# Attention phase: softmax sums ahead of the last value product, and RMS, store and bank-read steps rescheduled to match

A Trainium2 kernel in raw Bass, reviewed for correctness before it was run.

## The reference

~~~python
import numpy as np
import jax
import jax.numpy as jnp
def _softmax(x, axis=-1):
    return jax.nn.softmax(x, axis=axis)
def _gelu(x):
    return jax.nn.gelu(x, approximate=True)
def _silu(x):
    return jax.nn.silu(x)
def _sigmoid(x):
    return jax.nn.sigmoid(x)
def _layernorm(x, axis=-1, eps=1e-05):
    m = jnp.mean(x, axis=axis, keepdims=True)
    v = jnp.var(x, axis=axis, keepdims=True)
    return (x - m) / jnp.sqrt(v + eps)
def _scatter_add(tgt, idx, src, axis=0):
    return tgt.at[idx].add(src)
def _segment_sum(src, seg, n):
    return jax.ops.segment_sum(src, seg, n)
kernel_name = 'mk_decoder_postln_d1_seqx_r4_195c32'
def setup_inputs(seed: int=0):
    np.random.seed(seed)
    _w = jnp.asarray
    def _rec_inputs():
        import jax
        import jax.numpy as jnp
        _rk = jax.random.key(seed)
        x = 7.22e-05 + 1 * jax.random.normal(jax.random.fold_in(_rk, 1), (4, 512, 512), jnp.float32)
        _lenS = 512 - jax.random.randint(jax.random.fold_in(_rk, 7), (4,), 0, max(1, 512 // 4) + 1, jnp.int32)
        _lenS2 = 512 - jax.random.randint(jax.random.fold_in(_rk, 8), (4,), 0, max(1, 512 // 4) + 1, jnp.int32)
        _ctx_1024P = jax.random.normal(jax.random.fold_in(_rk, 11), (4, 16, 256), jnp.float32)
        _ctx_1024c = jax.random.dirichlet(jax.random.fold_in(_rk, 511), 0.3 * jnp.ones((16,), jnp.float32), (4, 512))
        _ctx_1024t = jnp.einsum('bsk,bkd->bsd', _ctx_1024c, _ctx_1024P)
        _ctx_1024t = _ctx_1024t * jax.lax.rsqrt(jnp.mean(jnp.square(_ctx_1024t)) + 1e-12) * 0.953939
        ctx_1024 = -0.000673644 + 1.00013 * (_ctx_1024t + 0.3 * jax.random.normal(jax.random.fold_in(_rk, 611), (4, 512, 256), jnp.float32))
        return (x, ctx_1024)
    x, ctx_1024 = _rec_inputs()
    def _L0_attn_setup():
        import jax, jax.numpy as jnp
        import numpy as np
        import math
        B, S, E, H = (2, 512, 512, 16)
        HD = E // H // 2
        DEPTH = 12
        LAMBDA_INIT = 0.8 - 0.6 * math.exp(-0.3 * DEPTH)
        EPS = 1e-05
        def _rope_interleaved(x, cos, sin):
            xe, xo = (x[..., 0::2], x[..., 1::2])
            c = cos[None, :, None, :]
            s = sin[None, :, None, :]
            oe = xe * c - xo * s
            oo = xe * s + xo * c
            return jnp.stack([oe, oo], axis=-1).reshape(x.shape)
        key = jax.random.key(seed)
        ks = jax.random.split(key, 10)
        sc = 0.02
        return {'x': jax.random.normal(ks[0], (B, S, E), jnp.float32), 'Wq': jax.random.normal(ks[1], (E, E), jnp.float32) * sc, 'Wk': jax.random.normal(ks[2], (E, E), jnp.float32) * sc, 'Wv': jax.random.normal(ks[3], (E, E), jnp.float32) * sc, 'Wo': jax.random.normal(ks[4], (E, E), jnp.float32) * sc, 'lambda_q1': jax.random.normal(ks[5], (HD,), jnp.float32) * 0.1, 'lambda_k1': jax.random.normal(ks[6], (HD,), jnp.float32) * 0.1, 'lambda_q2': jax.random.normal(ks[7], (HD,), jnp.float32) * 0.1, 'lambda_k2': jax.random.normal(ks[8], (HD,), jnp.float32) * 0.1, 'gamma': jnp.ones((2 * HD,), jnp.float32)}
    _L0_attn_all = _L0_attn_setup()
    _L0_attn_in = {k: v for k, v in _L0_attn_all.items() if k in ('Wq', 'Wk', 'Wv', 'Wo', 'lambda_q1', 'lambda_k1', 'lambda_q2', 'lambda_k2', 'gamma')}
    del _L0_attn_all
    def _L0_xattn_setup():
        import jax, jax.numpy as jnp
        import numpy as np
        B, S1, S2, DCA = (2, 512, 256, 16)
        QDIM, KDIM, H = (512, 256, 16)
        HD = QDIM // H
        SCALE = HD ** (-0.5)
        EPS = 1e-06
        DCA_WEIGHT = 1.0
        def _ln(t, w, b):
            m = jnp.mean(t, axis=-1, keepdims=True)
            v = jnp.var(t, axis=-1, keepdims=True)
            return (t - m) * jax.lax.rsqrt(v + EPS) * w + b
        def _attn(q, k, v):
            s = jnp.einsum('bhqd,bhkd->bhqk', q, k) * SCALE
            p = jax.nn.softmax(s, axis=-1)
            return jnp.einsum('bhqk,bhkd->bhqd', p, v)
        key = jax.random.key(seed)
        ks = jax.random.split(key, 8)
        w = lambda k, shape: jax.random.normal(k, shape, jnp.float32) * 0.02
        return {'x': jax.random.normal(ks[0], (B, S1, QDIM), jnp.float32), 'y': jax.random.normal(ks[1], (B, S2 + DCA, KDIM), jnp.float32), 'Wq': w(ks[2], (QDIM, QDIM)), 'bq': jnp.zeros((QDIM,), jnp.float32), 'Wk': w(ks[3], (KDIM, QDIM)), 'bk': jnp.zeros((QDIM,), jnp.float32), 'Wv': w(ks[4], (KDIM, QDIM)), 'bv': jnp.zeros((QDIM,), jnp.float32), 'Wkv_dca': w(ks[5], (KDIM, 2 * QDIM)), 'bkv_dca': jnp.zeros((2 * QDIM,), jnp.float32), 'qn_w': jnp.ones((HD,), jnp.float32), 'qn_b': jnp.zeros((HD,), jnp.float32), 'kn_w': jnp.ones((HD,), jnp.float32), 'kn_b': jnp.zeros((HD,), jnp.float32), 'kn_dca_w': jnp.ones((HD,), jnp.float32), 'kn_dca_b': jnp.zeros((HD,), jnp.float32), 'Wo': w(ks[6], (QDIM, QDIM)), 'bo': jnp.zeros((QDIM,), jnp.float32)}
    _L0_xattn_all = _L0_xattn_setup()
    _L0_xattn_in = {k: v for k, v in _L0_xattn_all.items() if k in ('Wq', 'bq', 'Wk', 'bk', 'Wv', 'bv', 'Wkv_dca', 'bkv_dca', 'qn_w', 'qn_b', 'kn_w', 'kn_b', 'kn_dca_w', 'kn_dca_b', 'Wo', 'bo')}
    del _L0_xattn_all
    def _L0_ffn_setup():
        import jax, jax.numpy as jnp
        import numpy as np
        DIM = 512
        HID = 1408
        ZERO_POINT = 128.0
        def _qlinear(x, wq, scale):
            W = (wq.astype(jnp.float32) - ZERO_POINT) * scale[:, None]
            return jnp.einsum('bsd,hd->bsh', x, W)
        key = jax.random.key(seed)
        ks = jax.random.split(key, 7)
        B, S = (4, 512)
        sg = jax.random.uniform(ks[1], (HID,)) * (0.02 / np.sqrt(DIM)) + 0.0001
        su = jax.random.uniform(ks[3], (HID,)) * (0.02 / np.sqrt(DIM)) + 0.0001
        sd = jax.random.uniform(ks[5], (DIM,)) * (0.02 / np.sqrt(HID)) + 0.0001
        return {'x': jax.random.normal(ks[0], (B, S, DIM), dtype=jnp.float32), 'wq_gate': jax.random.randint(ks[2], (HID, DIM), 0, 64, dtype=jnp.int32), 's_gate': sg, 'wq_up': jax.random.randint(ks[4], (HID, DIM), 0, 64, dtype=jnp.int32), 's_up': su, 'wq_down': jax.random.randint(ks[6], (DIM, HID), 0, 64, dtype=jnp.int32), 's_down': sd}
    _L0_ffn_all = _L0_ffn_setup()
    _L0_ffn_in = {k: v for k, v in _L0_ffn_all.items() if k in ('wq_gate', 's_gate', 'wq_up', 's_up', 'wq_down', 's_down')}
    del _L0_ffn_all
    return {'x': x, 'ctx_1024': ctx_1024, 'L0_attn_Wq': _L0_attn_in['Wq'], 'L0_attn_Wk': _L0_attn_in['Wk'], 'L0_attn_Wv': _L0_attn_in['Wv'], 'L0_attn_Wo': _L0_attn_in['Wo'], 'L0_attn_lambda_q1': _L0_attn_in['lambda_q1'], 'L0_attn_lambda_k1': _L0_attn_in['lambda_k1'], 'L0_attn_lambda_q2': _L0_attn_in['lambda_q2'], 'L0_attn_lambda_k2': _L0_attn_in['lambda_k2'], 'L0_attn_gamma': _L0_attn_in['gamma'], 'L0_xattn_Wq': _L0_xattn_in['Wq'], 'L0_xattn_bq': _L0_xattn_in['bq'], 'L0_xattn_Wk': _L0_xattn_in['Wk'], 'L0_xattn_bk': _L0_xattn_in['bk'], 'L0_xattn_Wv': _L0_xattn_in['Wv'], 'L0_xattn_bv': _L0_xattn_in['bv'], 'L0_xattn_Wkv_dca': _L0_xattn_in['Wkv_dca'], 'L0_xattn_bkv_dca': _L0_xattn_in['bkv_dca'], 'L0_xattn_qn_w': _L0_xattn_in['qn_w'], 'L0_xattn_qn_b': _L0_xattn_in['qn_b'], 'L0_xattn_kn_w': _L0_xattn_in['kn_w'], 'L0_xattn_kn_b': _L0_xattn_in['kn_b'], 'L0_xattn_kn_dca_w': _L0_xattn_in['kn_dca_w'], 'L0_xattn_kn_dca_b': _L0_xattn_in['kn_dca_b'], 'L0_xattn_Wo': _L0_xattn_in['Wo'], 'L0_xattn_bo': _L0_xattn_in['bo'], 'L0_ffn_wq_gate': _L0_ffn_in['wq_gate'], 'L0_ffn_s_gate': _L0_ffn_in['s_gate'], 'L0_ffn_wq_up': _L0_ffn_in['wq_up'], 'L0_ffn_s_up': _L0_ffn_in['s_up'], 'L0_ffn_wq_down': _L0_ffn_in['wq_down'], 'L0_ffn_s_down': _L0_ffn_in['s_down']}
def reference(x, ctx_1024, L0_attn_Wq, L0_attn_Wk, L0_attn_Wv, L0_attn_Wo, L0_attn_lambda_q1, L0_attn_lambda_k1, L0_attn_lambda_q2, L0_attn_lambda_k2, L0_attn_gamma, L0_xattn_Wq, L0_xattn_bq, L0_xattn_Wk, L0_xattn_bk, L0_xattn_Wv, L0_xattn_bv, L0_xattn_Wkv_dca, L0_xattn_bkv_dca, L0_xattn_qn_w, L0_xattn_qn_b, L0_xattn_kn_w, L0_xattn_kn_b, L0_xattn_kn_dca_w, L0_xattn_kn_dca_b, L0_xattn_Wo, L0_xattn_bo, L0_ffn_wq_gate, L0_ffn_s_gate, L0_ffn_wq_up, L0_ffn_s_up, L0_ffn_wq_down, L0_ffn_s_down):
    import jax
    import jax.numpy as jnp
    def _L0_attn_ref(x, Wq, Wk, Wv, Wo, lambda_q1, lambda_k1, lambda_q2, lambda_k2, gamma):
        import jax, jax.numpy as jnp
        import numpy as np
        import math
        B, S, E, H = (2, 512, 512, 16)
        HD = E // H // 2
        DEPTH = 12
        LAMBDA_INIT = 0.8 - 0.6 * math.exp(-0.3 * DEPTH)
        EPS = 1e-05
        def _rope_interleaved(x, cos, sin):
            xe, xo = (x[..., 0::2], x[..., 1::2])
            c = cos[None, :, None, :]
            s = sin[None, :, None, :]
            oe = xe * c - xo * s
            oo = xe * s + xo * c
            return jnp.stack([oe, oo], axis=-1).reshape(x.shape)
        b, t, _ = x.shape
        angle = 1.0 / 2500 ** jnp.linspace(0.0, 1.0, HD // 2, dtype=jnp.float32)
        freqs = jnp.arange(t, dtype=jnp.float32)[:, None] * angle
        cos, sin = (jnp.cos(freqs), jnp.sin(freqs))
        q = (x @ Wq.T).reshape(b, t, 2 * H, HD)
        k = (x @ Wk.T).reshape(b, t, 2 * H, HD)
        v = (x @ Wv.T).reshape(b, t, H, 2 * HD)
        q = _rope_interleaved(q, cos, sin)
        k = _rope_interleaved(k, cos, sin)
        q = q.reshape(b, t, H, 2, HD)
        k = k.reshape(b, t, H, 2, HD)
        q1, q2 = (q[:, :, :, 0], q[:, :, :, 1])
        k1, k2 = (k[:, :, :, 0], k[:, :, :, 1])
        scale = HD ** (-0.5)
        s1 = jnp.einsum('bthd,bshd->bhts', q1, k1) * scale
        p1 = jax.nn.softmax(s1, axis=-1)
        o1 = jnp.einsum('bhts,bshd->bthd', p1, v)
        s2 = jnp.einsum('bthd,bshd->bhts', q2, k2) * scale
        p2 = jax.nn.softmax(s2, axis=-1)
        o2 = jnp.einsum('bhts,bshd->bthd', p2, v)
        lam1 = jnp.exp(jnp.sum(lambda_q1 * lambda_k1))
        lam2 = jnp.exp(jnp.sum(lambda_q2 * lambda_k2))
        lam = lam1 - lam2 + LAMBDA_INIT
        attn = o1 - lam * o2
        rms = jax.lax.rsqrt(jnp.mean(attn * attn, axis=-1, keepdims=True) + EPS)
        attn = attn * rms * gamma
        attn = attn * (1.0 - LAMBDA_INIT)
        attn = attn.reshape(b, t, H * 2 * HD)
        return attn @ Wo.T
    def _L0_xattn_ref(x, y, Wq, bq, Wk, bk, Wv, bv, Wkv_dca, bkv_dca, qn_w, qn_b, kn_w, kn_b, kn_dca_w, kn_dca_b, Wo, bo):
        import jax, jax.numpy as jnp
        import numpy as np
        B, S1, S2, DCA = (2, 512, 256, 16)
        QDIM, KDIM, H = (512, 256, 16)
        HD = QDIM // H
        SCALE = HD ** (-0.5)
        EPS = 1e-06
        DCA_WEIGHT = 1.0
        def _ln(t, w, b):
            m = jnp.mean(t, axis=-1, keepdims=True)
            v = jnp.var(t, axis=-1, keepdims=True)
            return (t - m) * jax.lax.rsqrt(v + EPS) * w + b
        def _attn(q, k, v):
            s = jnp.einsum('bhqd,bhkd->bhqk', q, k) * SCALE
            p = jax.nn.softmax(s, axis=-1)
            return jnp.einsum('bhqk,bhkd->bhqd', p, v)
        b, s1, _ = x.shape
        y_dca = y[:, -DCA:, :]
        y_main = y[:, :-DCA, :]
        kv_dca = (y_dca @ Wkv_dca + bkv_dca).reshape(b, DCA, 2, H, HD)
        k_dca = _ln(kv_dca[:, :, 0], kn_dca_w, kn_dca_b)
        v_dca = kv_dca[:, :, 1]
        s2 = y_main.shape[1]
        q = _ln((x @ Wq + bq).reshape(b, s1, H, HD), qn_w, qn_b)
        kv = jnp.concatenate([y_main @ Wk + bk, y_main @ Wv + bv], axis=-1)
        kv = kv.reshape(b, s2, H, 2 * HD)
        k = _ln(kv[..., :HD], kn_w, kn_b)
        v = kv[..., HD:]
        qT = q.transpose(0, 2, 1, 3)
        ctx = _attn(qT, k.transpose(0, 2, 1, 3), v.transpose(0, 2, 1, 3))
        ctx = ctx.transpose(0, 2, 1, 3).reshape(b, s1, QDIM)
        ctx_dca = _attn(qT, k_dca.transpose(0, 2, 1, 3), v_dca.transpose(0, 2, 1, 3))
        ctx_dca = ctx_dca.transpose(0, 2, 1, 3).reshape(b, s1, QDIM)
        ctx = ctx + DCA_WEIGHT * ctx_dca
        return ctx @ Wo + bo
    def _L0_ffn_ref(x, wq_gate, s_gate, wq_up, s_up, wq_down, s_down):
        import jax, jax.numpy as jnp
        import numpy as np
        DIM = 512
        HID = 1408
        ZERO_POINT = 128.0
        def _qlinear(x, wq, scale):
            W = (wq.astype(jnp.float32) - ZERO_POINT) * scale[:, None]
            return jnp.einsum('bsd,hd->bsh', x, W)
        gate = _qlinear(x, wq_gate, s_gate)
        gate = jax.nn.silu(gate)
        up = _qlinear(x, wq_up, s_up)
        return _qlinear(gate * up, wq_down, s_down)
    x = _layernorm(x + _L0_attn_ref(x, L0_attn_Wq, L0_attn_Wk, L0_attn_Wv, L0_attn_Wo, L0_attn_lambda_q1, L0_attn_lambda_k1, L0_attn_lambda_q2, L0_attn_lambda_k2, L0_attn_gamma), axis=-1)
    x = _layernorm(x + _L0_xattn_ref(x, ctx_1024, L0_xattn_Wq, L0_xattn_bq, L0_xattn_Wk, L0_xattn_bk, L0_xattn_Wv, L0_xattn_bv, L0_xattn_Wkv_dca, L0_xattn_bkv_dca, L0_xattn_qn_w, L0_xattn_qn_b, L0_xattn_kn_w, L0_xattn_kn_b, L0_xattn_kn_dca_w, L0_xattn_kn_dca_b, L0_xattn_Wo, L0_xattn_bo), axis=-1)
    x = _layernorm(x + _L0_ffn_ref(x, L0_ffn_wq_gate, L0_ffn_s_gate, L0_ffn_wq_up, L0_ffn_s_up, L0_ffn_wq_down, L0_ffn_s_down), axis=-1)
    return x
_drawn_inputs = setup_inputs
def setup_inputs(seed=0):
    import zlib
    import numpy as np
    out = dict(_drawn_inputs(seed))
    spreads = {'L0_attn_gamma': (1.0, 0.6),
     'L0_xattn_bq': (0.0, 0.705),
     'L0_xattn_bk': (0.0, 0.1),
     'L0_xattn_bv': (0.0, 0.1),
     'L0_xattn_bkv_dca': (0.0, 0.1),
     'L0_xattn_qn_w': (1.0, 0.6),
     'L0_xattn_qn_b': (0.0, 0.8),
     'L0_xattn_kn_w': (1.0, 0.6),
     'L0_xattn_kn_b': (0.0, 2.0),
     'L0_xattn_kn_dca_w': (1.0, 0.6),
     'L0_xattn_kn_dca_b': (0.0, 2.0),
     'L0_xattn_bo': (0.0, 0.1)}
    factors = {'L0_attn_lambda_q1': 24.563,
     'L0_attn_lambda_q2': 200.0,
     'L0_attn_lambda_k2': 8.0,
     'L0_ffn_s_gate': 5.975,
     'L0_ffn_s_up': 6.724,
     'L0_ffn_s_down': 3.033}
    for name, (base, spread) in spreads.items():
        noise = np.random.default_rng([zlib.crc32(name.encode()), seed]).standard_normal(out[name].shape)
        drawn = base * np.exp(spread * noise) if base else spread * noise
        out[name] = jnp.asarray(drawn.astype(out[name].dtype))
    for name, factor in factors.items():
        out[name] = (out[name] * factor).astype(out[name].dtype)
    return out
~~~

## The kernel before

This version passed the check below.

Parts that the change does not touch are left out, as marked.

~~~python
from contextlib import ExitStack
import concourse.bass as bass
from concourse import mybir
F32 = mybir.dt.float32
F32R = mybir.dt.float32r
I32 = mybir.dt.int32
ALU = mybir.AluOpType
ACT = mybir.ActivationFunctionType
AX_X = mybir.AxisListType.X
ENGINES = [mybir.EngineType.SP, mybir.EngineType.DVE, mybir.EngineType.Activation,
           mybir.EngineType.Pool, mybir.EngineType.PE]
P = 128
B, S, E = 4, 512, 512
H, HW = 16, 32
HD = HW // 2
PAIRS = HD // 2
CD, DCA = 256, 16
MAIN = S - DCA
HID = 1408
TT = S // P
EC = E // P
CC = CD // P
FC = HID // P
G = P // HW
ZERO_POINT = 128.0
LAMBDA_INIT = 0.8 - 0.6 * 2.718281828459045 ** (-0.3 * 12)
RMS_EPS, LN_EPS, HEAD_EPS = 1e-05, 1e-05, 1e-06
BATCHES = 2
LOOP_SEMS = 180
DMA = 16
LN_AND_EXP = "natural_log_exp_and_others"
def loop_over_batch(nc, ctx, names, build, batches=1):
    sems = {n: ctx.enter_context(nc.semaphore(n, num=LOOP_SEMS + i)) for i, n in enumerate(names)}
# ... lines 34 to 37 left out
class Banks:
# ... lines 39 to 48 left out
    def round(self, key):
        return self.at[key] // len(self.tiles)
def three_products(pe, out, weights, moving, first, last):
    (w_hi, w_lo), (m_hi, m_lo) = weights, moving
    pe.matmul(out, w_hi, m_hi, start=first, stop=False)
    pe.matmul(out, w_hi, m_lo, start=False, stop=False)
    return pe.matmul(out, w_lo, m_hi, start=False, stop=last)
def split_weights(nc, ctx, name, sources, width, integers=False, centre=()):
    hi = ctx.enter_context(nc.sbuf_tensor(f"{name}_hi", [P, width * len(sources)], F32R))
    lo = ctx.enter_context(nc.sbuf_tensor(f"{name}_lo", [P, width * len(sources)], F32R))
    where = {}
    slots = 4
    with ExitStack() as inner:
        raw = inner.enter_context(nc.sbuf_tensor(f"{name}_raw", [P, slots, width], I32 if integers else F32))
        mean = inner.enter_context(nc.sbuf_tensor(f"{name}_mean", [P, slots, width // HW], F32))
        raw_in = [inner.enter_context(nc.semaphore(f"{name}_raw_in{n}")) for n in range(slots)]
        hi_done = inner.enter_context(nc.semaphore(f"{name}_hi_done"))
        lo_done = inner.enter_context(nc.semaphore(f"{name}_lo_done"))
        centred = inner.enter_context(nc.semaphore(f"{name}_centred"))
# ... lines 68 to 111 left out
def self_projections(nc, t, scratch):
    with ExitStack() as ctx:
        sources = [((m, k), t[m][k * P:(k + 1) * P, :]) for m in ("wq", "wk", "wv") for k in range(EC)]
        w = split_weights(nc, ctx, "w1", sources, E)
        sb = lambda n, shape, dt=F32: ctx.enter_context(nc.sbuf_tensor(n, shape, dt))
        trig = sb("trig", [P, 2, S])
        x_raw = sb("x_raw", [P, EC, S])
        x_hi, x_lo = sb("x_hi", [P, EC, S], F32R), sb("x_lo", [P, EC, S], F32R)
        products = sb("rope_products", [P, 2, 4, S])
        rotated = sb("rotated", [P, 2, 2 * S])
        parts = sb("parts", [P, 2, 2, 2 * S])
        v = sb("v_out", [P, TT, E])
        psum = [ctx.enter_context(nc.psum_tensor(f"ps1_{n}", [P, S], F32)) for n in range(8)]
        trig_in = ctx.enter_context(nc.semaphore("trig_in"))
# ... lines 126 to 137 left out
        def build(block, b, sems):
# ... lines 139 to 157 left out
            def _(act):
# ... lines 159 to 169 left out
                for n in range(TT):
                    act.wait_ge(bank.full(("v", n, 0)), bank.round(("v", n, 0)) + 1)
                    act.activation(v[:, n, :], bank.tile(("v", n, 0))[:, :], ACT.Copy).then_inc(sems["v_done"], 1)
# ... lines 173 to 175 left out
            def _(pool):
                for n in range(len(turns)):
                    pool.wait_ge(sems["products_ready"], n + 1)
                    if n >= 2:
                        pool.wait_ge(sems["hi_done"], n - 1)
                    pool.tensor_tensor(rotated[:, n % 2, 0:S], products[:, n % 2, 0, :], products[:, n % 2, 1, :],
                                       ALU.subtract)
                    pool.tensor_tensor(rotated[:, n % 2, S:2 * S], products[:, n % 2, 2, :],
                                       products[:, n % 2, 3, :], ALU.add).then_inc(sems["rotated_ready"], 1)
                    pool.wait_ge(sems["hi_done"], n + 1)
                    pool.wait_ge(sems["rotated_ready"], n + 1)
# ... lines 187 to 189 left out
            def _(dve):
# ... lines 191 to 195 left out
                for n, (m, j) in enumerate(turns):
# ... lines 197 to 200 left out
                    dve.tensor_tensor(products[:, n % 2, 0, :], bank.tile(even)[:, :], trig[:, 0, :], ALU.mult)
                    dve.tensor_tensor(products[:, n % 2, 2, :], bank.tile(even)[:, :], trig[:, 1, :],
                                      ALU.mult)
                    dve.wait_ge(bank.full(odd), bank.round(odd) + 1)
                    dve.tensor_tensor(products[:, n % 2, 1, :], bank.tile(odd)[:, :], trig[:, 1, :],
                                      ALU.mult)
                    dve.tensor_tensor(products[:, n % 2, 3, :], bank.tile(odd)[:, :], trig[:, 0, :],
                                      ALU.mult).then_inc(sems["products_ready"], 1)
            @block.tensor
            def _(pe):
                for i, key in enumerate(order):
# ... lines 212 to 214 left out
                    for k in range(EC):
# ... lines 216 to 219 left out
                        if m == "v":
                            xk = tuple(a[:, j * P:(j + 1) * P] for a in xk)
                            mm = three_products(pe, bank.tile(key)[:, :], xk, w["wv", k], k == 0, k == EC - 1)
                        else:
                            c = (2 * j + e) * P
                            wk = tuple(a[:, c:c + P] for a in w["w" + m, k])
                            mm = three_products(pe, bank.tile(key)[:, :], wk, xk, k == 0, k == EC - 1)
                    mm.then_inc(bank.full(key), 1)
        loop_over_batch(nc, ctx, names, build)
def attention(nc, t, scratch, kind):
    cross = kind == "cross"
    NHB = H // G if cross else 2 * H // G
    NH = BATCHES * NHB
    RW = HW if cross else HD
    SCALE = float(RW) ** -0.5
    BIAS = 96
    ROWS = BIAS + (4 if cross else 2)
    NK = MAIN if cross else S
    NM = 2 * 16 if cross else 16
    STEPS = NH * TT
    SLOTS, PB = 4, 4
    with ExitStack() as ctx:
        sb = lambda n, shape, dt=F32: ctx.enter_context(nc.sbuf_tensor(f"{kind}_{n}", shape, dt))
# ... lines 243 to 246 left out
        NV = TT + cross
# ... lines 248 to 265 left out
        ps_s = [ctx.enter_context(nc.psum_tensor(f"{kind}_ps_s{n}", [P, S], F32)) for n in range(2)]
        ps_t = [ctx.enter_context(nc.psum_tensor(f"{kind}_ps_t{n}", [P, 2 * S], F32)) for n in range(2)]
        ps_o = ctx.enter_context(nc.psum_tensor(f"{kind}_ps_o", [P, S], F32))
        ps_l = ctx.enter_context(nc.psum_tensor(f"{kind}_ps_l", [P, S], F32))
        sem = lambda n: ctx.enter_context(nc.semaphore(f"{kind}_{n}"))
        const_in, const_set, lam_in, lam_done = sem("const_in"), sem("const_set"), sem("lam_in"), sem("lam_done")
        with nc.Block() as block:
            @block.sync
            def _(sp):
                sp.dma_start(ident[:, :], t["ident"]).then_inc(const_in, DMA)
                sp.dma_start(head_mean[:, :], t["head_mean"]).then_inc(const_in, DMA)
                sp.dma_start(key_rows[BIAS:BIAS + 4, :], t["key_rows"]).then_inc(const_in, DMA)
                if not cross:
                    for n, name in enumerate(("lambda_q1", "lambda_k1", "lambda_q2", "lambda_k2")):
                        sp.dma_start(lam[:, n, :], t[name].partition_broadcast(P)).then_inc(lam_in, DMA)
# ... lines 281 to 283 left out
            def _(dve):
                dve.memset(ones[:, :], 1.0)
                dve.memset(q_stack[:, :, :, :].bitcast(F32), 0.0)
                dve.memset(k_stack[:, :, :, :].bitcast(F32), 0.0).then_inc(const_set, 1)
                dve.wait_ge(const_set, 1)
                if cross:
                    dve.wait_ge(const_in, 3 * DMA)
                    for n in range(SLOTS):
                        for u in range(4):
                            dve.tensor_copy(k_stack[BIAS:ROWS, n, u, :], key_rows[BIAS:ROWS, :])
                else:
                    dve.memset(k_stack[BIAS:ROWS, :, :, :].bitcast(F32), 1.0)
                    dve.wait_ge(lam_in, 5 * DMA)
                    for n in range(2):
                        dve.tensor_tensor(lam_work[:, n, :], lam[:, 2 * n, :], lam[:, 2 * n + 1, :],
                                          ALU.mult).then_inc(lam_done, 1)
                    dve.wait_ge(lam_done, 2)
                    dve.tensor_reduce(lam_sums[:, :], lam_work[:, 0:2, :], AX_X, ALU.add).then_inc(lam_done, 1)
                    dve.tensor_scalar(gamma[:, 1:2], gamma[:, 0:1], 1.0 - LAMBDA_INIT, None, ALU.mult)
                    dve.wait_ge(lam_done, 4)
                    dve.scalar_tensor_tensor(neg_lam[:, :], lam_work[:, 2, 1:2], -LAMBDA_INIT, lam_work[:, 2, 0:1],
                                             ALU.add, ALU.subtract)
            @block.scalar
            def _(act):
                if not cross:
                    act.wait_ge(lam_done, 3)
                    act.activation(lam_work[:, 2, 0:2], lam_sums[:, :], ACT.Exp).then_inc(lam_done, 1)
        def early(h):
            return [("scores", h, u, n) for u in range(4) for n in range(TT)]
        SHARE = (0, 6, 9, 12, 16)
        uses = {-1: early(0) + [("maxima", 0)] + early(1) + [("maxima", 1)]}
        for h in range(NH):
            for c in range(TT):
                u = []
                if c == 0 and 2 <= h + 1 < NH:
                    u.append(("maxima", h + 1))
                if h + 2 < NH:
                    u += early(h + 2)[SHARE[c]:SHARE[c + 1]]
                if not cross and c == 2 and h % 2 == 0 and h:
                    u.append(("rms", h // 2 - 1))
                uses[TT * h + c] = u
        uses[STEPS] = [] if cross else [("rms", NH // 2 - 1)]
        use_at = {key: i for i, key in enumerate(k for st in range(-1, STEPS + 1) for k in uses[st])}
        products = {st: [] for st in range(STEPS + 3)}
        for h in range(NH):
            for c, st in enumerate((2, 2, 3) if cross else (1, 2, 3)):
                products[TT * h + st].append(("pv", h, c))
            products[TT * h + TT] += [("pv", h, TT - 1), ("sum_last", h), ("sum_first", h)]
            if cross:
                products[TT * h + TT + 1] += [("dca", h), ("dca_sum", h)]
        product_at = {key: i for i, key in enumerate(k for st in range(STEPS + 3) for k in products[st])}
        results = [k for k in product_at if k[0] == "dca" or k[0] == "pv" and k[2] == TT - 1]
        result_at = {key: i for i, key in enumerate(results)}
        sum_of = {key: ("dca_sum" if key[0] == "dca" else "sum_first", key[1]) for key in results}
        names = ["v_in0", "v_in1", *(f"{n}{i}" for n in ("stack_in", "bias_in") for i in range(SLOTS)),
                 "scores_ready", "scores_read", "turned_hi", "shifted_ready",
                 "exp_done", "added", "products_done", "log_done", "inverse_done", "output_read",
                 "diff_done", "squares_done", "rms_log", "rms_done", "out_done",
                 "out_stored0", "out_stored1"]
        NOUTB = NHB if cross else NHB // 2
        NOUT = BATCHES * NOUTB
        assert BATCHES == 2
        NB = 4 if cross else 2
        def build(block, b, sems):
            stack_in = [sems[f"stack_in{n}"] for n in range(SLOTS)]
            bias_in = [sems[f"bias_in{n}"] for n in range(SLOTS)]
            out_stored = [sems[f"out_stored{n}"] for n in range(2)]
            def scratch_of(name, batch):
                rest = " ".join("defg"[:len(scratch[name].shape) - 1])
                return scratch[name].rearrange(f"(i j) {rest} -> i j {rest}", j=BATCHES)[bass.ds(b, 1), batch]
            @block.sync
            def _(sp):
                def gather(h):
                    if h >= SLOTS:
                        sp.wait_ge(sems["shifted_ready"], 2 * TT * (h - SLOTS + 1))
                    batch, hb = divmod(h, NHB)
                    for m, stack, kinds in (("q", q_stack, (0, 0, 1)), ("k", k_stack, (0, 1, 0))):
                        for term, part in enumerate(kinds):
                            if cross:
                                src = scratch_of("c" + m, batch)[:, part, hb]
                            else:
                                r0 = (hb % 4) * 4 * HD
                                src = scratch_of(m, batch)[:, part, hb // 4, r0:r0 + 4 * HD]
                            sp.dma_start(stack[term * RW:(term + 1) * RW, h % SLOTS, :, :].bitcast(F32),
                                         src.rearrange("a (c r) n -> r (a c) n", c=4)
                                         ).then_inc(stack_in[h % SLOTS], DMA)
                def bias(h):
                    sp.wait_ge(sems["scores_read"], use_at["maxima", h] + 1)
                    for n in range(NB):
                        part = (m_hi, m_lo)[n % 2]
                        sp.dma_start(
                            q_stack[BIAS + n:BIAS + n + 1, h % SLOTS, :, :].bitcast(F32)
                            .rearrange("a u (t n) -> a (u t) n", t=TT),
                            part[16 * (n // 2):16 * (n // 2) + 16, h % 2, :]).then_inc(bias_in[h % SLOTS], DMA)
                def store(g):
                    sp.wait_ge(sems["out_done"], g + 1)
                    batch, gb = divmod(g, NOUTB)
                    sp.dma_start(scratch_of("ctx" if cross else "attn", batch)[:, gb]
                                 .rearrange("a p n -> p (a n)"), out[:, g % 2, :]).then_inc(out_stored[g % 2], DMA)
                gather(0)
                gather(1)
                for batch in range(BATCHES):
                    sp.dma_start(v[:, batch, :, :].rearrange("p t n -> p (t n)"),
                                 scratch_of("cv" if cross else "v", batch).rearrange("a p n -> p (a n)")
                                 ).then_inc(sems[f"v_in{batch}"], DMA)
                gather(2)
                bias(0)
                gather(3)
                bias(1)
                for h in range(NH):
                    if h + SLOTS < NH:
                        gather(h + SLOTS)
                    if h + 2 < NH:
                        bias(h + 2)
                    if not cross and h % 2 == 0 and h:
                        store(h // 2 - 1)
                    if cross and h:
                        store(h - 1)
                store(NOUT - 1)
                for n in range(2):
                    sp.wait_ge(out_stored[n], DMA * ((NOUT + 1 - n) // 2))
            @block.tensor
            def _(pe):
                def run(key):
                    i = use_at[key]
                    if i >= 2:
                        pe.wait_ge(sems["scores_read"], i - 1)
                    bank = ps_s[i % 2]
                    if key[0] == "scores":
                        _, h, u, n = key
                        if u == 0 and n == 0:
                            pe.wait_ge(stack_in[h % SLOTS], 6 * DMA * (h // SLOTS + 1))
                        pe.matmul(bank[:, :], q_stack[0:BIAS, h % SLOTS, u, n * P:(n + 1) * P],
                                  k_stack[0:BIAS, h % SLOTS, u, :], start=True, stop=True
                                  ).then_inc(sems["scores_ready"], 1)
                    elif key[0] == "maxima":
                        pe.wait_ge(sems["scores_read"], use_at["scores", key[1], 3, TT - 1] + 1)
                        pe.transpose(bank[0:NM, 0:P], neg_max[:, key[1] % 2, :], ident[:, :]
                                     ).then_inc(sems["scores_ready"], 1)
                    else:
                        pe.wait_ge(sems["squares_done"], key[1] + 1)
                        pe.matmul(bank[:, :], head_mean[:, :], mean_sq[:, 0, :], start=True, stop=True
                                  ).then_inc(sems["scores_ready"], 1)
                def shifted(st, pair):
                    h, c = divmod(st, TT)
                    if c == 0 and pair == 0:
                        pe.wait_ge(bias_in[h % SLOTS], NB * DMA * (h // SLOTS + 1))
                    e = 2 * st + pair
                    if e >= 2:
                        pe.wait_ge(sems["exp_done"], e - 1)
                    for i in range(2):
                        mm = pe.matmul(ps_t[pair][:, i * S:(i + 1) * S],
                                       k_stack[0:ROWS, h % SLOTS, 2 * pair + i, c * P:(c + 1) * P],
                                       q_stack[0:ROWS, h % SLOTS, 2 * pair + i, :], start=True, stop=True)
                    mm.then_inc(sems["shifted_ready"], 1)
                def product(key):
                    kind_of, h = key[:2]
                    batch, hb = divmod(h, NHB)
                    c = key[2] if kind_of == "pv" else TT - 1
                    sums = kind_of in ("sum_last", "sum_first", "dca_sum")
                    begins = kind_of in ("sum_last", "dca_sum", "dca") or kind_of == "pv" and c == 0
                    ends = kind_of in ("sum_first", "dca_sum", "dca") or kind_of == "pv" and c == TT - 1
                    if kind_of == "sum_first":
                        pe.wait_ge(sems["added"], 4 * (h + 1))
                        moving = partial[:, h % 2]
                    else:
                        pe.wait_ge(sems["exp_done"], 2 * (TT * h + c + 1))
                        moving = probs[:, (TT * h + c) % PB]
                    if kind_of == "pv" and hb == 0 and c == 0:
                        pe.wait_ge(sems[f"v_in{batch}"], DMA)
                    if begins:
                        former = result_at[("dca", h) if kind_of in ("dca", "dca_sum") else ("pv", h, TT - 1)]
                        if former:
                            pe.wait_ge(sems["log_done" if sums else "output_read"], former)
                    for u in range(4):
                        rows = slice(HW * u, HW * (u + 1))
                        if sums:
                            w = ones[:, :]
                            if cross and kind_of != "sum_first":
                                w = last_keys[:, 1 if kind_of == "dca_sum" else 0, :]
                        else:
                            head = 4 * hb + u if cross else G * (hb // 2) + u
                            w = v[:, batch, TT if kind_of == "dca" else c, head * HW:(head + 1) * HW]
                        mm = pe.matmul((ps_l if sums else ps_o)[rows, :], w, moving[:, u, :], start=begins, stop=ends)
                    mm.then_inc(sems["products_done"], 1)
                for key in uses[-1]:
                    run(key)
                for st in range(STEPS + 3):
                    early_ones = list(uses[st]) if st < STEPS else []
                    others = ([("shifted", pair) for pair in range(2)] if st < STEPS else []) + products[st]
                    for n, key in enumerate(others):
                        if key[0] == "shifted":
                            shifted(st, key[1])
                        else:
                            product(key)
                        for early_key in early_ones[n * len(early_ones) // len(others):
                                                    (n + 1) * len(early_ones) // len(others)]:
                            run(early_key)
                for key in uses[STEPS]:
                    run(key)
            @block.scalar
            def _(act):
                def inverse(key):
                    n = result_at[key]
                    if n:
                        act.wait_ge(sems["inverse_done"], n)
                    act.wait_ge(sems["products_done"], product_at[sum_of[key]] + 1)
                    act.activation(log_sum[:, :], ps_l[:, :], ACT.Ln).then_inc(sems["log_done"], 1)
                    act.wait_ge(sems["log_done"], n + 1)
                    if n:
                        act.wait_ge(sems["output_read"], n)
                    act.activation(inv_sum[:, :], log_sum[:, :], ACT.Exp, scale=-1.0).then_inc(sems["inverse_done"], 1)
                def rms(g):
                    act.wait_ge(sems["scores_read"], use_at["rms", g] + 1)
                    act.activation(mean_sq[:, 0, :], mean_sq[:, 1, :], ACT.Ln).then_inc(sems["rms_log"], 1)
                    act.wait_ge(sems["rms_log"], g + 1)
                    act.activation(mean_sq[:, 1, :], mean_sq[:, 0, :], ACT.Exp, scale=-0.5).then_inc(sems["rms_done"], 1)
                nc.scalar.preload_act_table_set(LN_AND_EXP)
                for st in range(STEPS + 3):
                    if st < STEPS:
                        for pair in range(2):
                            act.wait_ge(sems["shifted_ready"], 2 * st + pair + 1)
                            if st >= PB and pair == 0:
                                h, c = divmod(st - PB, TT)
                                last = ("pv", h, c) if c < TT - 1 else ("dca_sum" if cross else "sum_last", h)
                                act.wait_ge(sems["products_done"], product_at[last] + 1)
                                if c < TT - 1:
                                    act.wait_ge(sems["added"], 4 * h + (2 if c < 2 else 4))
                            act.activation(probs[:, st % PB, 2 * pair:2 * pair + 2, :].rearrange("p u n -> p (u n)"),
                                           ps_t[pair][:, :], ACT.Exp, scale=SCALE).then_inc(sems["exp_done"], 1)
                    for key in products[st]:
                        if key in result_at:
                            inverse(key)
                    if not cross and st % (2 * TT) == 3 and st > 3 and st < STEPS:
                        rms(st // (2 * TT) - 1)
                if not cross:
                    rms(NH // 2 - 1)
            @block.gpsimd
            def _(pool):
                for h in range(NH):
                    for c in (1, 2):
                        for pair in range(2):
                            st = TT * h + c
                            total = partial[:, h % 2, 2 * pair:2 * pair + 2, :]
                            pool.wait_ge(sems["exp_done"], 2 * st + pair + 1)
                            if c == 1 and h >= 2:
                                pool.wait_ge(sems["products_done"], product_at["sum_first", h - 2] + 1)
                            if c == 2:
                                pool.wait_ge(sems["added"], 4 * h + pair + 1)
                            pool.tensor_tensor(total, probs[:, (st - 1) % PB, 2 * pair:2 * pair + 2, :] if c == 1 else total,
                                               probs[:, st % PB, 2 * pair:2 * pair + 2, :], ALU.add
                                               ).then_inc(sems["added"], 1)
            @block.vector
            def _(dve):
                def read(key):
                    i = use_at[key]
                    bank = ps_s[i % 2]
                    dve.wait_ge(sems["scores_ready"], i + 1)
                    if key[0] == "scores":
                        _, h, u, n = key
                        if u == 0 and n == 0 and h >= 2:
                            dve.wait_ge(sems["scores_ready"], use_at["maxima", h - 2] + 1)
                        col = 4 * u + n
                        if cross:
                            dve.tensor_reduce(neg_max[:, h % 2, col:col + 1], bank[:, 0:NK], AX_X, ALU.max,
                                              negate=True)
                            red = dve.tensor_reduce(neg_max[:, h % 2, 16 + col:17 + col], bank[:, NK:S], AX_X,
                                                    ALU.max, negate=True)
                        else:
                            red = dve.tensor_reduce(neg_max[:, h % 2, col:col + 1], bank[:, :], AX_X, ALU.max,
                                                    negate=True)
                        red.then_inc(sems["scores_read"], 1)
# ... lines 556 to 571 left out
                    n = result_at[key]
                    dve.wait_ge(sems["inverse_done"], n + 1)
                    dve.wait_ge(sems["products_done"], product_at[key] + 1)
                    if n % 2 == 0:
                        if n:
                            dve.wait_ge(sems["out_done"] if cross else sems["diff_done"], n // 2)
                        dve.tensor_tensor(first[:, :], ps_o[:, :], inv_sum[:, :], ALU.mult
                                          ).then_inc(sems["output_read"], 1)
                        return
                    dve.tensor_tensor(diff[:, 0, :], ps_o[:, :], inv_sum[:, :], ALU.mult).then_inc(sems["output_read"], 1)
                def combine(key):
                    n = result_at[key]
                    g = n // 2
                    dve.wait_ge(sems["output_read"], n + 1)
                    if cross:
                        if g >= 2:
                            dve.wait_ge(out_stored[g % 2], DMA * (g // 2))
                        dve.tensor_tensor(out[:, g % 2, :], diff[:, 0, :], first[:, :], ALU.add
                                          ).then_inc(sems["out_done"], 1)
                        return
                    dve.scalar_tensor_tensor(diff[:, 1, :], diff[:, 0, :], neg_lam[:, 0:1], first[:, :],
                                             ALU.mult, ALU.add).then_inc(sems["diff_done"], 1)
                    dve.wait_ge(sems["diff_done"], g + 1)
                    if g:
                        dve.wait_ge(sems["rms_done"], g)
                    dve.tensor_tensor(mean_sq[:, 0, :], diff[:, 1, :], diff[:, 1, :], ALU.mult
                                      ).then_inc(sems["squares_done"], 1)
                def finish(g):
                    dve.wait_ge(sems["rms_done"], g + 1)
                    if g >= 2:
                        dve.wait_ge(out_stored[g % 2], DMA * (g // 2))
                    dve.scalar_tensor_tensor(out[:, g % 2, :], diff[:, 1, :], gamma[:, 1:2], mean_sq[:, 1, :],
                                             ALU.mult, ALU.mult).then_inc(sems["out_done"], 1)
                for key in uses[-1]:
                    read(key)
                for st in range(STEPS + 3):
                    finished = [key for key in products.get(st - 1, []) if key in result_at]
                    early_ones = list(uses[st]) if st < STEPS else []
                    for key in early_ones[:1]:
                        read(key)
                    for key in finished:
                        normalise(key)
                    for key in early_ones[1:]:
                        read(key)
                    for key in finished:
                        if result_at[key] % 2:
                            combine(key)
                    if not cross and st % (2 * TT) == 3 and 3 < st < STEPS:
                        finish(st // (2 * TT) - 1)
                for key in uses[STEPS]:
                    read(key)
                if not cross:
                    finish(NH // 2 - 1)
        if cross:
            last_keys = sb("last_keys", [P, 2, HW])
            masks = sb("masks", [P, 2])
            mask_in, mask_set = sem("mask_in"), sem("mask_set")
            with nc.Block() as block:
                @block.sync
                def _(sp):
                    sp.dma_start(masks[:, :], t["masks"]).then_inc(mask_in, DMA)
                @block.vector
                def _(dve):
                    dve.wait_ge(mask_in, DMA)
                    for n in range(2):
                        dve.tensor_scalar(last_keys[:, n, :], ones[:, :], masks[:, n:n + 1], None, ALU.mult)
        loop_over_batch(nc, ctx, names, build, BATCHES)
def middle(nc, t, scratch):
    with ExitStack() as ctx:
        sources = [(("wo", k), t["wo"][k * P:(k + 1) * P, :]) for k in range(EC)]
        sources += [(("xwq", k), t["xwq"][k * P:(k + 1) * P, :]) for k in range(EC)]
        for m in ("xwk", "xwv"):
            sources += [((m, k), t[m][k * P:(k + 1) * P, :]) for k in range(CC)]
        for m, c in (("xwk_dca", 0), ("xwv_dca", E)):
            sources += [((m, k), t["xwkv_dca"][k * P:(k + 1) * P, c:c + E]) for k in range(CC)]
        centre = [p for p, _ in sources if p[0] in ("xwq", "xwk", "xwk_dca")]
        w = split_weights(nc, ctx, "w3", sources, E, centre=centre)
        sb = lambda n, shape, dt=F32: ctx.enter_context(nc.sbuf_tensor(f"m_{n}", shape, dt))
        DEPTH = 4
        a_raw = sb("a_raw", [P, EC, S])
        y_hi, y_lo = sb("y_hi", [P, EC, S], F32R), sb("y_lo", [P, EC, S], F32R)
        c_raw = sb("c_raw", [P, CC, S])
        c_hi, c_lo = sb("c_hi", [P, CC, S], F32R), sb("c_lo", [P, CC, S], F32R)
        x_in = sb("x_in", [P, TT, E])
        centred = sb("centred", [P, DEPTH, S])
        squares = sb("squares", [P, DEPTH, S])
# ... lines 658 to 671 left out
        psum = [ctx.enter_context(nc.psum_tensor(f"ps3_{n}", [P, S], F32)) for n in range(8)]
        const_in = ctx.enter_context(nc.semaphore("m_const_in"))
        bias_ready = ctx.enter_context(nc.semaphore("m_bias_ready"))
# ... lines 675 to 704 left out
        def build(block, b, sems):
# ... lines 706 to 735 left out
            def _(act):
# ... lines 737 to 743 left out
                def centre(n):
# ... lines 745 to 748 left out
                    ps = bank.tile((m, j))
# ... lines 750 to 763 left out
                def inverse(n):
# ... lines 765 to 768 left out
                    ps = bank.tile((m + "var", j))
# ... lines 770 to 786 left out
                for k in range(EC):
                    full(act, ("turn", k))
                    act.activation(y_hi[:, k, :], bank.tile(("turn", k))[:, :], ACT.Copy).then_inc(sems["y_hi_done"], 1)
# ... lines 790 to 817 left out
            def _(dve):
# ... lines 819 to 831 left out
                for n in range(TT):
                    full(dve, ("wo", n))
                    dve.tensor_tensor(z[:, n, :], bank.tile(("wo", n))[:, :], x_in[:, n, :], ALU.add
# ... lines 835 to 863 left out
                for n in range(TT + 1):
# ... lines 865 to 869 left out
                    dve.tensor_tensor(v[:, n % 2, :], bank.tile(key)[:, :], bv[:, n // TT, :], ALU.add
# ... lines 871 to 875 left out
                for k in range(EC):
                    full(dve, ("turn", k))
                    dve.wait_ge(sems["y_hi_done"], k + 1)
                    dve.tensor_tensor(y_lo[:, k, :], bank.tile(("turn", k))[:, :], y_hi[:, k, :].bitcast(F32),
# ... lines 880 to 883 left out
            def _(pe):
                for key in order:
                    m, j = key
                    ps = bank.tile(key)
# ... lines 888 to 937 left out
def ffn(nc, t, scratch):
    with ExitStack() as ctx:
# ... lines 940 to 944 left out
        sb = lambda n, shape, dt=F32: ctx.enter_context(nc.sbuf_tensor(f"f_{n}", shape, dt))
# ... lines 946 to 956 left out
        ps_y = [ctx.enter_context(nc.psum_tensor(f"ps5_y{n}", [P, S], F32)) for n in range(TT)]
        ps_h = [ctx.enter_context(nc.psum_tensor(f"ps5_h{n}", [P, S], F32)) for n in range(4)]
        const_in = ctx.enter_context(nc.semaphore("f_const_in"))
# ... lines 960 to 975 left out
        def build(block, b, sems):
# ... lines 977 to 995 left out
            def _(act):
# ... lines 997 to 1006 left out
                for k in range(EC):
                    full(act, ("turn", k))
                    act.activation(y_hi[:, k, :], bank.tile(("turn", k))[:, :], ACT.Copy).then_inc(sems["y_hi_done"], 1)
                for c in range(FC):
# ... lines 1011 to 1013 left out
                    act.activation(silu[:, :], bank.tile(("wg", c))[:, :], ACT.Silu, scale=s_up[:, 0, c:c + 1]
# ... lines 1015 to 1021 left out
            def _(dve):
# ... lines 1023 to 1046 left out
                for k in range(EC):
                    full(dve, ("turn", k))
                    dve.wait_ge(sems["y_hi_done"], k + 1)
                    dve.tensor_tensor(y_lo[:, k, :], bank.tile(("turn", k))[:, :], y_hi[:, k, :].bitcast(F32),
                                      ALU.subtract).then_inc(sems["y_lo_done"], 1)
                for c in range(FC):
# ... lines 1053 to 1057 left out
                    dve.scalar_tensor_tensor(hidden[:, c % 2, :], bank.tile(("wu", c))[:, :], s_up[:, 1, c:c + 1],
# ... lines 1059 to 1072 left out
            def _(pe):
# ... lines 1074 to 1081 left out
                for k in range(EC):
                    ps = bank.tile(("turn", k))
# ... lines 1084 to 1098 left out
                for c in range(FC):
                    for i, m in enumerate(("wg", "wu")):
# ... lines 1101 to 1107 left out
                        for k in range(EC):
# ... lines 1109 to 1111 left out
                            mm = three_products(pe, bank.tile(key)[:, :], wk, (y_hi[:, k, :], y_lo[:, k, :]),
# ... lines 1113 to 1118 left out
def build(nc, t):
    scratch = {}
    for name, shape in (("q", (B, 2, 2, 2 * P, S)), ("k", (B, 2, 2, 2 * P, S)), ("v", (B, P, TT * E)),
                        ("attn", (B, EC, P, S)), ("x1", (B, S, E)), ("cq", (B, 2, EC, P, S)),
                        ("ck", (B, 2, EC, P, S)), ("cv", (B, P, (TT + 1) * E)), ("ctx", (B, EC, P, S))):
        scratch[name] = nc.dram_tensor(f"scratch_{name}", shape, F32).ap()
# ... lines 1125 to 1132 left out
def kernel(**inputs):
# ... lines 1134 to 1141 left out
    arrays = {
# ... lines 1143 to 1151 left out
        "gamma": np.tile(a["L0_attn_gamma"], G)[:, None],
        "head_bias": np.stack([v.reshape(EC, P).T for v in head_biases], 1),
        "head_affine": np.stack([np.tile(a["L0_xattn_" + n], G) for n in
# ... lines 1155 to 1161 left out
    arrays["trig"] = np.tile(np.stack([np.cos(phase), np.sin(phase)], 1), (P // PAIRS, 1, 1)).astype(f)
# ... lines 1163 to 1170 left out
    t = {n: nc.dram_tensor(f"in_{n}", v.shape, mybir.dt.from_np(v.dtype), kind="ExternalInput").ap()
         for n, v in arrays.items()}
    t["out"] = nc.dram_tensor("result", (B, S, E), F32, kind="ExternalOutput").ap()
# ... lines 1174 to 1177 left out
~~~

## The change

The change takes the softmax normalisation off the critical path. The row-sum matmuls of each head group now come before its last value product, so ScalarE can compute the log and inverse while TensorE still works on the output. VectorE empties the output bank first in each step. The self-attention RMS matmul, its ScalarE part, the final scaling and the store each move later, so that no engine waits for them, and the wait that frees a `probs` slot now names the new last reader.

~~~diff
--- before.py
+++ after.py
@@ -318,20 +318,20 @@
                 if c == 0 and 2 <= h + 1 < NH:
                     u.append(("maxima", h + 1))
                 if h + 2 < NH:
                     u += early(h + 2)[SHARE[c]:SHARE[c + 1]]
-                if not cross and c == 2 and h % 2 == 0 and h:
+                if not cross and c == 3 and h % 2 == 0 and h:
                     u.append(("rms", h // 2 - 1))
                 uses[TT * h + c] = u
         uses[STEPS] = [] if cross else [("rms", NH // 2 - 1)]
         use_at = {key: i for i, key in enumerate(k for st in range(-1, STEPS + 1) for k in uses[st])}
         products = {st: [] for st in range(STEPS + 3)}
         for h in range(NH):
             for c, st in enumerate((2, 2, 3) if cross else (1, 2, 3)):
                 products[TT * h + st].append(("pv", h, c))
-            products[TT * h + TT] += [("pv", h, TT - 1), ("sum_last", h), ("sum_first", h)]
+            products[TT * h + TT] += [("sum_last", h), ("sum_first", h), ("pv", h, TT - 1)]
             if cross:
-                products[TT * h + TT + 1] += [("dca", h), ("dca_sum", h)]
+                products[TT * h + TT + 1] += [("dca_sum", h), ("dca", h)]
         product_at = {key: i for i, key in enumerate(k for st in range(STEPS + 3) for k in products[st])}
         results = [k for k in product_at if k[0] == "dca" or k[0] == "pv" and k[2] == TT - 1]
         result_at = {key: i for i, key in enumerate(results)}
         sum_of = {key: ("dca_sum" if key[0] == "dca" else "sum_first", key[1]) for key in results}
@@ -394,9 +394,9 @@
                     if h + SLOTS < NH:
                         gather(h + SLOTS)
                     if h + 2 < NH:
                         bias(h + 2)
-                    if not cross and h % 2 == 0 and h:
+                    if not cross and h % 2 and h > 1:
                         store(h // 2 - 1)
                     if cross and h:
                         store(h - 1)
                 store(NOUT - 1)
@@ -504,18 +504,18 @@
                         for pair in range(2):
                             act.wait_ge(sems["shifted_ready"], 2 * st + pair + 1)
                             if st >= PB and pair == 0:
                                 h, c = divmod(st - PB, TT)
-                                last = ("pv", h, c) if c < TT - 1 else ("dca_sum" if cross else "sum_last", h)
+                                last = ("dca", h) if cross and c == TT - 1 else ("pv", h, c)
                                 act.wait_ge(sems["products_done"], product_at[last] + 1)
                                 if c < TT - 1:
                                     act.wait_ge(sems["added"], 4 * h + (2 if c < 2 else 4))
                             act.activation(probs[:, st % PB, 2 * pair:2 * pair + 2, :].rearrange("p u n -> p (u n)"),
                                            ps_t[pair][:, :], ACT.Exp, scale=SCALE).then_inc(sems["exp_done"], 1)
                     for key in products[st]:
                         if key in result_at:
                             inverse(key)
-                    if not cross and st % (2 * TT) == 3 and st > 3 and st < STEPS:
+                    if not cross and st % (2 * TT) == TT and TT < st < STEPS:
                         rms(st // (2 * TT) - 1)
                 if not cross:
                     rms(NH // 2 - 1)
             @block.gpsimd
@@ -606,18 +606,16 @@
                     read(key)
                 for st in range(STEPS + 3):
                     finished = [key for key in products.get(st - 1, []) if key in result_at]
                     early_ones = list(uses[st]) if st < STEPS else []
-                    for key in early_ones[:1]:
-                        read(key)
                     for key in finished:
                         normalise(key)
-                    for key in early_ones[1:]:
+                    for key in early_ones:
                         read(key)
                     for key in finished:
                         if result_at[key] % 2:
                             combine(key)
-                    if not cross and st % (2 * TT) == 3 and 3 < st < STEPS:
+                    if not cross and st % (2 * TT) == TT + 1 and TT < st < STEPS:
                         finish(st // (2 * TT) - 1)
                 for key in uses[STEPS]:
                     read(key)
                 if not cross:
~~~

## The check

The check is the build for the chip, then a run in the instruction-level simulator with its race detector on. The run must end, and the outputs must be finite and agree with the reference within bounds. The ways it can end:

A. it passes
B. a data race: two accesses to the same memory (SBUF, PSUM or DRAM) that nothing orders, a PSUM bank conflict among them
C. a semaphore race: a wait that different increments can meet, or an increment or clear that is not ordered with a wait and can change what the wait sees
D. deadlock or hang: instructions wait on each other for ever, whether the build finds the cycle, the simulator stops, or the run times out
E. NaN or inf turns up in an output or on the way
F. wrong values: finite, but they differ from the reference by more than the check allows
G. a read of memory that was never written or still holds another tile's data, or an access out of bounds
H. the build refuses the kernel: no space, an operand or instruction that the hardware rules do not allow, or a check of the builder such as low-precision accumulation
I. the chip stops the program with an error

## The review, before the run

Sizes. Self attention has NH=16, STEPS=64 and g=0..7. Cross attention has NH=8 and STEPS=32.

**Product order.** `product_at` is built from the same `products` lists that TensorE walks, so counts on `products_done` follow the new order. ScalarE waits for `sum_first` or `dca_sum`. VectorE waits for the `pv` or `dca` key itself. Safe.

**`probs` reuse.** Slot 3 is read last by `sum_last` and then `pv(h,3)` in self attention, and by `dca_sum` and then `dca` in cross attention. `last = ("dca", h) if cross and c == TT - 1 else ("pv", h, c)` names the last reader each time. Slots 0 to 2 keep their `added` wait. Safe.

**`ps_o` and `ps_l`.** `sum_last` waits for `log_done` >= former, and `dca_sum` for 2h+1. `pv(h,0)` and `dca` wait for `output_read`. The two accumulators are separate PSUM tensors, so `pv(h,3)` can run while ScalarE reads `ps_l`. Safe.

**Normalise before reads.** At VectorE step 4h+5, `normalise` needs TensorE and ScalarE step 4h+4. Those need only bank reads that VectorE made by step 4h+4. There is no cycle. In cross attention `dca` waits for `output_read` >= 2h+1, which VectorE supplies at step 4h+5 without needing `dca`. Safe.

**RMS chain.**
- `combine(g)` is at VectorE step 8g+9.
- The RMS matmul and its read are at 8g+11.
- ScalarE `rms(g)` is at 8g+12 and `finish(g)` at 8g+13.
- `combine(g+1)` overwrites `diff[:, 1, :]` at 8g+17, after `finish(g)`.

The order is right for g=0..6, and g=7 runs after the loop.

**Guards at the first trip.** ScalarE uses `st % (2 * TT) == TT and TT < st < STEPS`. Step 4 is excluded and the calls fall at 12, 20, ..., 60, giving `rms(0..6)`. VectorE uses `st % (2 * TT) == TT + 1 and TT < st < STEPS`. Here st=5 satisfies 5 % 8 == 5 and 4 < 5 < 64, so the code calls `finish(5 // 8 - 1)`, which is `finish(-1)`. The old guard, `== 3 and 3 < st`, excluded its first match. The new lower bound was not raised with the residue.

**What `finish(-1)` does.** `dve.wait_ge(sems["rms_done"], g + 1)` waits for 0 and passes. `g >= 2` is false. It then multiplies `diff[:, 1, :]` by `mean_sq[:, 1, :]` into `out[:, 1, :]` and increments `out_done`. On the first trip `combine(0)` first writes `diff[:, 1, :]` at step 9, and `mean_sq[:, 1, :]` is first filled after the RMS matmul of step 11. Both operands are unwritten by this phase.

**What those bytes hold.** The projection phase's visible tensors reach about 124 KiB per partition. The stacks, `v`, `probs` and `partial` take 128 KiB here. If `diff` and `mean_sq` are allocated after those, their bytes were never written and read as NaN. Their allocation lines are not shown. An earlier placement would give stale finite data instead.

**`out_done` is one ahead.** Stores 0 to 5 are still ordered behind their `finish`, because `bias(h + 2)` waits for a later `scores_read`. At h=15 there is no `bias`. `store(6)` waits for `out_done` >= 7, which `finish(5)` now meets, so it reads `out[:, 0, :]` unordered with `finish(6)`. `store(7)` has the same fault with `finish(7)`. That race comes near the end of the trip, long after step 5. The NaN in `out[:, 1, :]` is overwritten by `finish(1)` before any store, so it shows only if intermediate values are checked.

**Deadlock.** The extra increment only loosens waits. `finish(6)` and `finish(7)` need 48 on `out_stored`, from stores 0,2,4 and 1,3,5, all of which are issued. No hang.

Least trusted place: the VectorE guard before `finish(st // (2 * TT) - 1)`.

A 0.02, B 0.20, C 0.02, D 0.01, E 0.50, F 0.03, G 0.20, H 0.01, I 0.01

Forecast: E

## The result

The version read memory that it had not written, or went out of bounds.

~~~text
RuntimeError: Attempt to read data for sbuf tensor self_diff (id: 39) accessed memory that's uninitialized
~~~

## The repair

A later version passed the same check. Against the failing version:

~~~diff
--- before.py
+++ after.py
@@ -508,19 +508,19 @@
                                 last = ("dca", h) if cross and c == TT - 1 else ("pv", h, c)
                                 act.wait_ge(sems["products_done"], product_at[last] + 1)
                                 if c < TT - 1:
                                     act.wait_ge(sems["added"], 4 * h + (2 if c < 2 else 4))
                             act.activation(probs[:, st % PB, 2 * pair:2 * pair + 2, :].rearrange("p u n -> p (u n)"),
                                            ps_t[pair][:, :], ACT.Exp, scale=SCALE).then_inc(sems["exp_done"], 1)
                     for key in products[st]:
                         if key in result_at:
                             inverse(key)
-                    if not cross and st % (2 * TT) == TT and TT < st < STEPS:
+                    if not cross and st % (2 * TT) == TT and 2 * TT < st < STEPS:
                         rms(st // (2 * TT) - 1)
                 if not cross:
                     rms(NH // 2 - 1)
             @block.gpsimd
             def _(pool):
                 for h in range(NH):
                     for c in (1, 2):
                         for pair in range(2):
                             st = TT * h + c
@@ -608,19 +608,19 @@
                     finished = [key for key in products.get(st - 1, []) if key in result_at]
                     early_ones = list(uses[st]) if st < STEPS else []
                     for key in finished:
                         normalise(key)
                     for key in early_ones:
                         read(key)
                     for key in finished:
                         if result_at[key] % 2:
                             combine(key)
-                    if not cross and st % (2 * TT) == TT + 1 and TT < st < STEPS:
+                    if not cross and st % (2 * TT) == TT + 1 and 2 * TT < st < STEPS:
                         finish(st // (2 * TT) - 1)
                 for key in uses[STEPS]:
                     read(key)
                 if not cross:
                     finish(NH // 2 - 1)
         if cross:
             last_keys = sb("last_keys", [P, 2, HW])
             masks = sb("masks", [P, 2])
             mask_in, mask_set = sem("mask_in"), sem("mask_set")
~~~

## Which parts matter

Each of these was run through the same check:

- only the part of the repair at lines 517 to 517 (from `if not cross and st % (2 * TT) == TT and TT < st < STEPS:`) of the failing version: read memory that it had not written, or went out of bounds, as before
- only the part of the repair at lines 617 to 617 (from `if not cross and st % (2 * TT) == TT + 1 and TT < st < STEPS:`) of the failing version: passed the check

## Why

The fault is one guard on VectorE in the self-attention phase: `if not cross and st % (2 * TT) == TT + 1 and TT < st < STEPS:`. With TT=4 and STEPS=64 it means st % 8 == 5 and 4 < st < 64. The steps that match are 5, 13, 21, ..., 61. The intended calls are `finish(0)` to `finish(6)` at 13 to 61. Step 5 is one match too many, and there `st // (2 * TT) - 1` is 5 // 8 - 1 = -1.

The old guard was `st % (2 * TT) == 3 and 3 < st < STEPS`. Its lower bound equalled its residue, so the first match, step 3, was excluded. The change moved the residue to TT + 1 but set the bound at TT, which no longer excludes the first match.

On the first trip VectorE reaches step 5 like this:

- `finished` comes from `products[4]` and holds only `("pv", 0, 3)`, result 0. `normalise` takes the even branch and writes `first`. Nothing in `diff` is written.
- The bank reads of step 5 follow. `combine` is skipped, because result 0 is even.
- `finish(-1)` runs. `dve.wait_ge(sems["rms_done"], g + 1)` asks for 0, so it holds nothing back. `g >= 2` is false.
- `dve.scalar_tensor_tensor(out[:, g % 2, :], diff[:, 1, :], gamma[:, 1:2], mean_sq[:, 1, :],` reads `diff[:, 1, :]`.

The only visible writer of `diff[:, 1, :]` is `combine`, first called for result 1 at step 9. `diff[:, 0, :]` is first written at step 9 too, in `normalise`. So at step 5 no part of `diff` has been written, and the simulator refuses the read by name: `self_diff`. By the visible code `mean_sq[:, 1, :]` would be unwritten as well: `rms(0)` reads it at step 12, after waiting for the bank read of the RMS matmul at step 11, and that matmul is the first of its kind. The message does not mention it.

The repair raises the bound on line 617 to `2 * TT < st`. The matches then start at 13, so `finish(-1)` is never issued. The runs decide: this line alone passed the check. It is a cure, because the stray instruction disappears together with its write to `out[:, 1, :]` and its extra increment of `out_done`.

The other repaired line, 517 on ScalarE, has no part in the fault. Its condition is st % 8 == 4 with TT < st. The first match is step 4, and 4 < 4 is false, so the calls already fell at 12, 20, ..., 60. Raising the bound to 8 selects the same steps. Alone it left the failure unchanged. It only makes the two guards look alike.

The reordered products, the new `probs` wait, the later store and the later `rms` step all remain in the version that passed with line 617 alone.

The extra `out_done` would also have let `store(6)` pass its wait for 7 after `finish(5)`, and `store(7)` after `finish(6)`. The failing run stopped earlier, so whether the race detector would report this is not run. The evidence also does not settle whether `mean_sq` would have been refused next.

## On a chip

By the code, yes, though not by the garbage itself: `finish(1)` overwrites `out[:, 1, :]` before any store of it. The harm is the extra `out_done` increment, which lets `store(6)` and `store(7)` start without waiting for `finish(6)` and `finish(7)` respectively, so stale attention output could go to DRAM. This rests on the code alone and was not run on a chip.

## The review in hindsight

The review found the cause. The deciding step was listing the steps each guard selects, which gave `finish(-1)` at step 5 on VectorE and cleared the ScalarE guard. Both findings were confirmed by the partial runs.

It chose another letter: E at 0.50, with G at 0.20. The step that went wrong is "If `diff` and `mean_sq` are allocated after those, their bytes were never written and read as NaN." It took the outcome to be a NaN carried into `out[:, 1, :]`, and asked where the tensors might lie in SBUF. The check stopped at the read itself. The review had already stated what mattered: "Both operands are unwritten by this phase." The first write of `diff[:, 1, :]` is at step 9 and the read is at step 5, which describes a read of memory that was never written or still holds another tensor's data, letter G, whatever value the bytes would have given.

## What to carry to other kernels

When a modular guard is moved to another residue, list the first few steps it selects and the index each passes on; a bound that excluded the old first match may admit the new one. Two guards with the same lower bound and different residues need separate lists, as here where one was right and the other was not. An index of -1 can slip through every wait, because `g + 1` becomes 0 and `g >= 2` is false. When the SBUF operands that a VectorE instruction reads have no earlier write, forecast the refused read rather than the value it might carry.
